# A change to a kernel

A Trainium2 kernel in Tile for eight cores. Each change is traced through the code before it is run; then its result is given, and at the end why.

## The inputs

From the reference program:

~~~python
kernel_name = 'mk_conv_preact_d1_conv_nchw256_e681e6'
_drawn_inputs = setup_float32
def setup_float32(seed: int = 0):
    np.random.seed(seed)
    _w = jnp.asarray
    def _rec_inputs():
        import jax
        import jax.numpy as jnp
        _gk = jax.random.key(0)
        x = 1.508e-05 + 1 * jax.random.normal(jax.random.fold_in(_gk, 1), (4, 256, 256, 256), jnp.float32)
        return x
    x = _rec_inputs()
    def _L0_conv_setup():
        import jax, jax.numpy as jnp
        import numpy as np
        N = 4
        C = 256
        H = 256
        W = 256
        P = 32
        W_GRAD = 0.5
        W_ACT = 0.5
        PROP = 0.5
        def _grad_mag(x):
            n, c, h, w = x.shape
            xf = x.reshape(n * c, 1, h, w)
            gx = jnp.array([[[[-1.0, 0.0, 1.0]]]], dtype=x.dtype)
            gy = jnp.array([[[[-1.0], [0.0], [1.0]]]], dtype=x.dtype)
            dn = ('NCHW', 'OIHW', 'NCHW')
            ex = jax.lax.conv_general_dilated(xf, gx, (1, 1), ((0, 0), (1, 1)), dimension_numbers=dn)
            ey = jax.lax.conv_general_dilated(xf, gy, (1, 1), ((1, 1), (0, 0)), dimension_numbers=dn)
            return (jnp.abs(ex) + jnp.abs(ey)).reshape(n, c, h, w)
        key = jax.random.key(0)
        x = jax.random.normal(key, (N, C, H, W), dtype=jnp.float32)
        return {'x': x}
    _L0_conv_all = _L0_conv_setup()
    _L0_conv_in = {k: v for k, v in _L0_conv_all.items() if k in ()}
    del _L0_conv_all
    return {
        "x": x,
    }
def setup_float32(seed=0):
    import zlib
    import numpy as np
    out = dict(_drawn_inputs(seed))
    spreads = {}
    factors = {}
    for name, (base, spread) in spreads.items():
        noise = np.random.default_rng([zlib.crc32(name.encode()), seed]).standard_normal(out[name].shape)
        drawn = base * np.exp(spread * noise) if base else spread * noise
        out[name] = jnp.asarray(drawn.astype(out[name].dtype))
    for name, factor in factors.items():
        out[name] = (out[name] * factor).astype(out[name].dtype)
    return out
def setup_inputs():
    return {k: jnp.asarray(v).astype(jnp.bfloat16) for k, v in setup_float32(0).items()}
~~~

## The kernel

This version passes the check below.

~~~python
from contextlib import ExitStack
import numpy as np
from concourse import mybir, bass
from concourse.libnrt import get_dma_mask_from_physical, PhysicalAddress, logical_to_physical_core_id
BF = mybir.dt.bfloat16
F32 = mybir.dt.float32
OP = mybir.AluOpType
AF = mybir.ActivationFunctionType
AX = mybir.AxisListType
ET = mybir.EngineType
N, C, H, W = 4, 256, 256, 256
NCORE = 8
SLOTS = 4
NRING = 3
NWARM = 12
NEL = 8 * H * W
TINY = -1e-37
def input_shard_spec():
    return {}
def _consts():
    p = np.arange(128)
    c, hs = p // 16, p % 16
    h2, c2, pr2 = p // 64, (p // 8) % 8, p % 8
    cols = {}
    m64 = np.arange(64)
    pair = ((c[:, None] == m64 // 8) & ((hs // 2)[:, None] == m64 % 8)).astype(np.float32)
    cols["pair"] = pair
    cols["pos"] = 0.5 * pair
    cols["neg"] = -0.5 * pair
    cols["sht"] = ((p[:, None] == p[None, :] - 1) & (hs[None, :] != 0)).astype(np.float32)
    cols["shb"] = ((p[:, None] == p[None, :] + 1) & (hs[None, :] != 15)).astype(np.float32)
    nb1 = sum(v.shape[1] for v in cols.values())
    for h in range(2):
        cols[f"exp{h}"] = (
            (h2[:, None] == h) & (c2[:, None] == c[None, :]) & (pr2[:, None] == (hs // 2)[None, :])
        ).astype(np.float32)
    cols["idx"] = np.broadcast_to(np.arange(256, dtype=np.float32), (128, 256)).copy()
    nb = sum(v.shape[1] for v in cols.values())
    cols["edge"] = np.stack([hs == 0, hs == 15], 1).astype(np.float32)
    cols["dsel"] = ((h2 * 8 + c2)[:, None] == np.arange(16)[None, :]).astype(np.float32)
    cols["prsel"] = (pr2[:, None] == np.arange(8)[None, :]).astype(np.float32)
    cols["rep8"] = ((p[:, None] < 8) & (p[:, None] == pr2[None, :])).astype(np.float32)
    eye = np.eye(128, dtype=np.float32)
    cols["i25"], cols["ihp"], cols["ihn"] = -2.5 * eye, 0.5 * eye, -0.5 * eye
    k8 = np.arange(8)
    cols["cvec"] = np.broadcast_to(1024.0 + 32.0 * ((k8 == 0) | (k8 == 7)), (128, 8)).astype(np.float32)
    off, o = {}, 0
    for k, v in cols.items():
        off[k] = (o, o + v.shape[1])
        o += v.shape[1]
    arr = np.concatenate(list(cols.values()), 1).astype(np.float32)
    cab = np.zeros((8, 128, 2), np.float32)
    for r in range(8):
        for q in range(2):
            cab[r, :, q] = 32 * r + 16 * q + 8 * h2 + c2
    return arr, off, nb1, nb, cab
def kernel(tc, ins, outs):
    nc = tc.nc
    x, out = ins["x"], outs[0]
    groups = [list(range(8))]
    arr, off, nb1, nb, cab = _consts()
    bfa = arr[:, :nb].astype(mybir.dt.np(BF))
    cbt = nc.inline_tensor(np.ascontiguousarray(bfa[:, :nb1]), name="cbt")
    cbt2 = nc.inline_tensor(np.ascontiguousarray(bfa[:, nb1:]), name="cbt2")
    cft = nc.inline_tensor(np.ascontiguousarray(arr[:, nb:]), name="cft")
    cabt = nc.inline_tensor(cab, name="cabt")
    pid = nc.sync.partition_id()
    with ExitStack() as es:
        P = lambda name, bufs: es.enter_context(tc.sbuf_pool(name=name, bufs=bufs))
        PS = lambda name, bufs: es.enter_context(tc.psum_pool(name=name, bufs=bufs))
        cp = P("cp", 1)
        xp = P("xp", 8)
        mp = P("mp", 2)
        rp = P("rp", NRING)
        gp_ = P("gp", 1)
        sp = P("sp", 2)
        kp = P("kp", 2)
        psA, psX, psM, psR = PS("psA", 2), PS("psX", 2), PS("psM", 2), PS("psR", 2)
        es.enter_context(tc.manual_schedule())
        def load(n, s):
            xt = xp.tile([128, 16, W], BF, name="xt")
            nc.sync.dma_start(
                out=xt[:].rearrange("p r w -> p (r w)"),
                in_=x[n, bass.ds(pid * 32 + 8 * s, 8)].rearrange("c (hs r) w -> (c hs) (r w)", r=16),
                cond=None if n < 2 else (pid != 0),
            )
            return xt
        junk = cp.tile([128, 16 * W], BF, name="junk")
        nc.gpsimd.memset(junk[:, 0:512], 1.0)
        inv = cp.tile([128, 128], F32, name="inv")
        nc.gpsimd.memset(inv[:], 1.0 / NEL)
        warm = cp.tile([128, 1], F32, name="warm")
        nc.scalar.activation(warm[:], inv[:, 0:1], AF.Sqrt)
        cb = cp.tile([128, nb1], BF, name="cb")
        nc.scalar.dma_start(out=cb[:], in_=cbt[:, :])
        xts = {0: [load(0, s) for s in range(4)]}
        cf = cp.tile([128, arr.shape[1] - nb], F32, name="cf")
        nc.sync.dma_start(out=cf[:], in_=cft[:, :])
        xts[1] = [load(1, s) for s in range(2)]
        cb2 = cp.tile([128, nb - nb1], BF, name="cb2")
        nc.sync.dma_start(out=cb2[:], in_=cbt2[:, :])
        cabs = cp.tile([128, 2], F32, name="cabs")
        nc.sync.dma_start(out=cabs[:], in_=cabt[bass.ds(pid, 1), :, :].rearrange("a p q -> (a p) q"))
        xts[1] += [load(1, s) for s in range(2, 4)]
        B = lambda k: cb[:, off[k][0]:off[k][1]] if off[k][1] <= nb1 else cb2[:, off[k][0] - nb1:off[k][1] - nb1]
        Fc = lambda k: cf[:, off[k][0] - nb:off[k][1] - nb]
        wps = psR.tile([128, 2, 256], F32, name="R")
        for i in range(NWARM):
            nc.tensor.matmul(wps[0:64], junk[:, 0:64], junk[:, 0:512], start=True, stop=True)
        tie = cp.tile([128, 2, 256], BF, name="tie")
        sums = []
        for q in range(2):
            t = cp.tile([128, 4], F32, name=f"sums{q}")
            nc.gpsimd.memset(t[:], 0.0)
            sums.append(t)
        def mmseq(seq):
            for o, wk, r, st, sp_ in seq:
                nc.tensor.matmul(o, B(wk), r, start=st, stop=sp_, skip_group_check=True)
        def zipped(a, b):
            r = []
            for i in range(max(len(a), len(b))):
                r += a[i:i + 1] + b[i:i + 1]
            mmseq(r)
        def scores(n):
            st = {"sv": []}
            mine = kp.tile([8, 2, 128], F32, name="mine")
            pr = []
            for q in range(2):
                pr.append(dict(
                    acc=psA.tile([128, 2, W], F32, name="acc"), xs=psX.tile([128, 2, W], F32, name="xs"),
                    xsb=kp.tile([128, 2, W], F32, name="xsb"), sums=sums[q]))
            half = lambda s: (64 * (s % 2), 64 * (s % 2) + 64)
            def sq(s):
                nc.scalar.activation(junk[:], xts[n][s][:].rearrange("p r w -> p (r w)"), AF.Square,
                                     accum_out=pr[s // 2]["sums"][:, 2 + s % 2:3 + s % 2])
            def xc(s):
                lo, hi = half(s)
                d = pr[s // 2]
                nc.scalar.activation(d["xsb"][lo:hi], d["xs"][lo:hi], AF.Copy, accum_out=d["sums"][lo:hi, s % 2:s % 2 + 1])
            def xs_mm(s):
                lo, hi = half(s)
                return [(pr[s // 2]["xs"][lo:hi], "pair", xts[n][s][:, 2 * j:2 * j + 2, :], j == 0, j == 7) for j in range(8)]
            def mx(s):
                xt = xts[n][s]
                t = mp.tile([128, 16, W], BF, name="m")
                nc.vector.tensor_tensor(t[:, :, 0:254], xt[:, :, 0:254], xt[:, :, 2:256], OP.max)
                lo, hi = half(s)
                A = pr[s // 2]["acc"][lo:hi]
                return [(A[:, :, 1:255], "pair", t[:, 2 * j:2 * j + 2, 0:254], j == 0, False) for j in range(8)]
            def my(s):
                xt = xts[n][s]
                t = mp.tile([128, 16, W], BF, name="m")
                nc.vector.tensor_tensor(t[:, 1:15, :], xt[:, 0:14, :], xt[:, 2:16, :], OP.max)
                lo, hi = half(s)
                A = pr[s // 2]["acc"][lo:hi]
                return [(A, "pair", t[:, 1 + 2 * j:3 + 2 * j, :], False, False) for j in range(7)]
            def stats_mm(q):
                d = pr[q]
                stp = psM.tile([128, 512], F32, name="psm")
                nc.tensor.matmul(stp[:, 0:4], inv[:], d["sums"][:], start=True, stop=True)
                d["stp"] = stp
            def stats(q):
                d = pr[q]
                mv = kp.tile([128, 4], F32, name="mv")
                nc.vector.tensor_copy(mv[:], d["stp"][:, 0:4])
                em = kp.tile([128, 2, 2], F32, name="em")
                nc.vector.tensor_tensor(em[:], mv[:, 0:2].unsqueeze(2).broadcast_to([128, 2, 2]),
                                        Fc("edge").unsqueeze(1).broadcast_to([128, 2, 2]), OP.mult)
                nv = kp.tile([128, 2], F32, name="nv")
                nc.vector.tensor_tensor(nv[:], mv[:, 0:2], mv[:, 0:2], OP.mult)
                nc.vector.tensor_tensor(nv[:], mv[:, 2:4], nv[:], OP.subtract)
                nc.vector.tensor_scalar(nv[:], nv[:], 0.0, 1e-5, OP.max, OP.add)
                d["mv"], d["em"], d["nv"] = mv, em, nv
            def shift(s):
                shp = psM.tile([128, 512], F32, name="psm")
                xt = xts[n][s]
                nc.tensor.matmul(shp[:, 0:256], B("sht"), xt[:, 15, :], start=True, stop=True)
                nc.tensor.matmul(shp[:, 256:512], B("shb"), xt[:, 0, :], start=True, stop=True)
                return shp
            def halo(s, shp):
                d = pr[s // 2]
                hal = sp.tile([128, 2, W], BF, name="hal")
                for e in range(2):
                    nc.scalar.activation(hal[:, e, :], shp[:, 256 * e:256 * e + 256], AF.Identity,
                                         bias=d["em"][:, s % 2, e:e + 1])
                return hal
            def sqrt(q):
                d = pr[q]
                sd = kp.tile([128, 2], F32, name="sd")
                nc.scalar.activation(sd[:], d["nv"][:], AF.Sqrt)
                d["sd"] = sd
            def ed(s, hal):
                xt = xts[n][s]
                t = sp.tile([128, 2, W], BF, name="ed")
                nc.vector.tensor_tensor(t[:], hal[:], xt[:, 1:15:13, :], OP.max)
                lo, hi = half(s)
                A = pr[s // 2]["acc"][lo:hi]
                return [(A, "pair", t[:], False, False), (A, "pos", xt[:, 0:16:15, :], False, False),
                        (A, "neg", hal[:], False, False)]
            def mm(s):
                xt = xts[n][s]
                t = mp.tile([128, 16, W], BF, name="m")
                nc.vector.tensor_scalar(t[:], xt[:], pr[s // 2]["mv"][:, s % 2:s % 2 + 1], None, OP.max)
                lo, hi = half(s)
                A = pr[s // 2]["acc"][lo:hi]
                return ([(A, "pair", t[:, 2 * j:2 * j + 2, :], False, False) for j in range(8)]
                        + [(A[:, :, 0:256:255], "pair", t[:, 2 * j:2 * j + 2, 1:255:253], False, j == 7) for j in range(8)])
            def patch_sums(q):
                A, xsb = pr[q]["acc"], pr[q]["xsb"]
                blk = lambda t: t[:].rearrange("p a (k w) -> p a k w", k=8)
                for o, wk, r in (
                    (A[:], "i25", xsb[:]),
                    (blk(A)[:, :, :, 0:32:31], "ihp", blk(xsb)[:, :, :, 0:32:31]),
                    (A[:, :, 32:225:32], "ihn", xsb[:, :, 31:224:32]),
                    (A[:, :, 31:224:32], "ihn", xsb[:, :, 32:225:32]),
                ):
                    nc.tensor.matmul(o, Fc(wk), r, start=False, stop=False, skip_group_check=True)
            def pretail(q):
                d = pr[q]
                mv = d["mv"]
                sv = kp.tile([128, 2, 4], F32, name=f"sv{q}")
                m16 = sp.tile([128, 2], BF, name="m16")
                nc.vector.tensor_copy(m16[:], mv[:, 0:2])
                nc.vector.reciprocal(sv[:, :, 0], d["sd"][:])
                nc.vector.scalar_tensor_tensor(sv[:, :, 1], mv[:, 0:2], -1.0, sv[:, :, 0], OP.mult, OP.mult)
                nc.vector.scalar_tensor_tensor(sv[:, :, 2], m16[:], -1.0, sv[:, :, 0], OP.mult, OP.mult)
                nc.vector.tensor_scalar(sv[:, :, 3], sv[:, :, 0], 2.0, None, OP.mult)
                st["sv"].append(sv)
                mP = kp.tile([128, 2], F32, name="mP")
                for h in range(2):
                    nc.vector.tensor_copy(mP[64 * h:64 * h + 64, :], sv[64 * h:64 * h + 64, h, 2:4])
                t1 = kp.tile([128, 8], F32, name="t1")
                nc.vector.tensor_scalar(t1[:], Fc("cvec"), mP[:, 0:1], None, OP.mult)
                d["t1"], d["mP"] = t1, mP
            def tail(q):
                d = pr[q]
                r1 = sp.tile([128, 8], F32, name="r1")
                nc.vector.tensor_reduce(r1[:], d["acc"][:].rearrange("p a (k w) -> p k a w", k=8), AX.XY, OP.add)
                S = kp.tile([128, 8], F32, name=f"S{q}")
                nc.vector.scalar_tensor_tensor(S[:], r1[:], d["mP"][:, 1:2], d["t1"][:], OP.mult, OP.add)
                st[f"S{q}"] = S
                rd = sp.tile([128, 16, 8], F32, name="rd")
                nc.vector.tensor_tensor(
                    rd[:], S[:].unsqueeze(1).broadcast_to([128, 16, 8]),
                    Fc("dsel").unsqueeze(2).broadcast_to([128, 16, 8]), OP.mult)
                gp = psM.tile([128, 512], F32, name="psm")
                nc.tensor.matmul(gp[0:8, 0:128], Fc("prsel"), rd[:].rearrange("p a b -> p (a b)"), start=True, stop=True)
                nc.scalar.copy(mine[:, q, :], gp[0:8, 0:128])
            sq(0)
            mmseq(xs_mm(0))
            xc(0)
            mmseq(mx(0))
            g = my(0)
            sq(1)
            zipped(xs_mm(1), g)
            xc(1)
            stats_mm(0)
            g = mx(1)
            sq_early = n > 0
            if sq_early:
                sq(2)
            zipped(xs_mm(2), g)
            mmseq(my(1))
            stats(0)
            sh0, sh1 = shift(0), shift(1)
            hal0, hal1 = halo(0, sh0), halo(1, sh1)
            sqrt(0)
            if not sq_early:
                sq(2)
            xc(2)
            sq(3)
            zipped(xs_mm(3), mx(2))
            xc(3)
            mmseq(my(2))
            patch_sums(0)
            g = ed(0, hal0)
            mmseq(g + mm(0))
            g = ed(1, hal1)
            mmseq(g + mm(1))
            pretail(0)
            mmseq(mx(3))
            stats_mm(1)
            mmseq(my(3))
            stats(1)
            sh2, sh3 = shift(2), shift(3)
            hal2, hal3 = halo(2, sh2), halo(3, sh3)
            sqrt(1)
            patch_sums(1)
            if n == 0:
                for q in range(2):
                    nc.vector.tensor_scalar(tie[:, q, :], B("idx"), cabs[:, q:q + 1], TINY, OP.is_lt, OP.mult)
            g = ed(2, hal2)
            mmseq(g + mm(2))
            g = ed(3, hal3)
            mmseq(g + mm(3))
            pretail(1)
            tail(0)
            tail(1)
            st["mine"] = mine
            return st
        def exchange(st):
            every = cp.tile([8, NCORE, 256], F32, name=f"every")
            with tc.collective(replica_groups=groups, shared_outs=[every[:]], sems=1) as cc:
                (rs,) = cc.sems
                inc = cc.remote_dma_broadcast_einops(
                    every[:], st["mine"][:].rearrange("p a b -> p (a b)"), remote_sem=rs, repeat="R p f -> S p R f")
                cc.wait_inc(rs, inc, acquire=[every[:]])
            st["every"] = every
        def apply(n, st):
            ev = st["every"][:].rearrange("p r (c k) -> p k (r c)", k=8)
            cnt = kp.tile([128, 2, 8], F32, name="cnt")
            jr = sp.tile([128, 256], BF, name="jr")
            mk = kp.tile([128, 2, 8], BF, name="mk")
            Rs = mp.tile([128, 8, 256], F32, name="m")
            def rank(q, k, src):
                nc.vector.scalar_tensor_tensor(jr[:], src, st[f"S{q}"][:, k:k + 1], tie[:, q, :],
                                               OP.subtract, OP.is_gt, accum_out=cnt[:, q, k:k + 1])
            def coef(q):
                sv = st["sv"][q]
                nc.vector.tensor_scalar(mk[:, q, :], cnt[:, q, :], 127.5, None, OP.is_lt)
                ep = psM.tile([128, 512], F32, name="psm")
                ab = kp.tile([128, 2, 2, 8], F32, name=f"ab{q}")
                for h in range(2):
                    nc.tensor.matmul(ep[:, 8 * h:8 * h + 8], B(f"exp{h}"), mk[:, q, :], start=True, stop=True)
                for h in range(2):
                    e = ep[:, 8 * h:8 * h + 8]
                    nc.vector.tensor_scalar(ab[:, h, 0, :], e, sv[:, h, 0:1], 1.0, OP.mult, OP.add)
                    nc.vector.tensor_scalar(ab[:, h, 1, :], e, sv[:, h, 1:2], None, OP.mult)
                return ab
            def affine(s, ab, act):
                xt, h = xts[n][s], s % 2
                for k in range(8):
                    v = xt[:, :, 32 * k:32 * k + 32]
                    if act:
                        nc.scalar.activation(v, v, AF.Identity, scale=ab[:, h, 0, k:k + 1], bias=ab[:, h, 1, k:k + 1])
                    else:
                        nc.vector.tensor_scalar(v, v, ab[:, h, 0, k:k + 1], ab[:, h, 1, k:k + 1], OP.mult, OP.add)
            for k2 in range(4):
                R = psR.tile([128, 2, 256], F32, name="R")
                nc.tensor.matmul(R[:], Fc("rep8")[0:8, :], ev[:, 2 * k2:2 * k2 + 2, :], start=True, stop=True)
                nc.scalar.copy(Rs[:, 2 * k2:2 * k2 + 2, :], R[:])
                for kk in range(2):
                    rank(0, 2 * k2 + kk, R[:, kk, :])
            ab = coef(0)
            affine(0, ab, False)
            affine(1, ab, True)
            for k in range(8):
                rank(1, k, Rs[:, k, :])
            ab = coef(1)
            affine(2, ab, False)
            affine(3, ab, False)
        def own_store(n, s):
            nc.sync.dma_start(
                out=out[n, 8 * s:8 * s + 8].rearrange("c (hs r) w -> (c hs) (r w)", r=16),
                in_=xts[n][s][:].rearrange("p r w -> p (r w)"), cond=(pid == 0))
        def round_(n, s, hf):
            recv = rp.tile([128, 7, 8 * W], BF, name="recv")
            src = xts[n][s]
            k = 8 * n + 2 * s + hf
            with tc.collective(replica_groups=groups, shared_outs=[recv[:]], sems=2,
                               alternate_barrier_sems=True, stream=f"ring{k % NRING}") as cc:
                rs, ls = cc.sems
                for arm in tc.SwitchCoreId([ET.Pool], n=128):
                    r = arm.logical % 8
                    base = arm.logical - r
                    if r == 0:
                        cc.wait_entry_barrier(synchronizes=[])
                        tot = sum(
                            bin(get_dma_mask_from_physical(logical_to_physical_core_id(base + t), int(arm))).count("1")
                            for t in range(1, 8))
                        cc.wait_inc(rs, tot, acquire=[recv[:]])
                    else:
                        tp = logical_to_physical_core_id(base)
                        pa = PhysicalAddress.from_phys(tp)
                        mask = get_dma_mask_from_physical(int(arm), tp)
                        piece = src[:, 8 * hf:8 * hf + 8, :]
                        cc.remote_dma(
                            recv[:, r - 1, :], piece.rearrange("p r w -> p (r w)"),
                            remote_sem=rs, local_sem=ls, pid=pa.pnc, routing_id=pa.rid, dma_engine_mask=mask)
                        cc.wait_inc(ls, bin(mask).count("1"), acquire_for_writing=[piece],
                                    block_collective=k >= 8 * N - 4)
            ov = out[n].rearrange("(r s c) (hs f rr) w -> r s f (c hs) (rr w)", r=8, s=4, hs=16, f=2)
            nc.sync.dma_start(
                out=ov[1:8, s, hf].rearrange("r p e -> p r e"), in_=recv[:], cond=(pid == 0))
        def stage(n, s):
            stg = gp_.tile([128, 16 * W], BF, name="stg")
            nc.sync.dma_start(out=stg[:], in_=x[n, 8 * s:8 * s + 8].rearrange("c (hs r) w -> (c hs) (r w)", r=16),
                              cond=(pid == 1 + s % 3))
            return stg
        def feed(n, s, stg):
            xt = xts[n][s]
            with tc.collective(replica_groups=groups, shared_outs=[xt[:]], sems=1,
                               alternate_barrier_sems=True, stream="feed") as cc:
                (rs,) = cc.sems
                for arm in tc.SwitchCoreId([ET.Pool], n=128):
                    r = arm.logical % 8
                    base = arm.logical - r
                    f = 1 + s % 3
                    if r == f:
                        tp = logical_to_physical_core_id(base)
                        pa = PhysicalAddress.from_phys(tp)
                        cc.remote_dma(xt[:].rearrange("p r w -> p (r w)"), stg[:], remote_sem=rs,
                                      pid=pa.pnc, routing_id=pa.rid,
                                      dma_engine_mask=get_dma_mask_from_physical(int(arm), tp))
                    else:
                        cc.wait_entry_barrier(synchronizes=[])
                        if r == 0:
                            mask = get_dma_mask_from_physical(logical_to_physical_core_id(base + f), int(arm))
                            cc.wait_inc(rs, bin(mask).count("1"), acquire=[xt[:]])
        sts = {0: scores(0)}
        exchange(sts[0])
        apply(0, sts[0])
        sts[1] = scores(1)
        due = None
        for s in range(SLOTS):
            own_store(0, s)
        for n in range(N):
            for s in range(SLOTS):
                if n:
                    own_store(n, s)
                round_(n, s, 0)
                round_(n, s, 1)
                nxt = None
                if n + 2 < N:
                    xts.setdefault(n + 2, []).append(load(n + 2, s))
                if due:
                    feed(*due)
                    if due[1] == SLOTS - 1:
                        sts[due[0]] = scores(due[0])
                    due = None
                if n + 2 < N:
                    due = (n + 2, s, stage(n + 2, s))
                if s == 2 and n + 1 < N:
                    exchange(sts[n + 1])
                    apply(n + 1, sts[n + 1])
~~~

## The check

Each version is built for the chip and then run in the instruction-level simulator with its race detector on. The run must end, and the outputs must be finite and agree with the reference within bounds. A version can fail by a data race, a semaphore race, a deadlock, NaN or inf, wrong values, a read of memory that it has not written, or a refusal by the build. The simulator fills memory that was never written with NaN and refuses most reads of bytes that still belong to an earlier tile. Tile gives a tile its slot at its first write; tiles of one tag take their slots in the order in which the code first writes them, while other ready work may be reordered; a deadlock over slots is found when the kernel is built.

## Change 1, to the kernel above

~~~diff
--- before.py
+++ after.py
@@ -11,7 +11,8 @@
 N, C, H, W = 4, 256, 256, 256
 NCORE = 8
 SLOTS = 4
-NRING = 3
+NB = 5
+STEPS = 16 * N
 NWARM = 12
 NEL = 8 * H * W
 TINY = -1e-37
@@ -69,16 +70,23 @@
         P = lambda name, bufs: es.enter_context(tc.sbuf_pool(name=name, bufs=bufs))
         PS = lambda name, bufs: es.enter_context(tc.psum_pool(name=name, bufs=bufs))
         cp = P("cp", 1)
-        xp = P("xp", 8)
         mp = P("mp", 2)
-        rp = P("rp", NRING)
         gp_ = P("gp", 1)
         sp = P("sp", 2)
         kp = P("kp", 2)
-        psA, psX, psM, psR = PS("psA", 2), PS("psX", 2), PS("psM", 2), PS("psR", 2)
+        psA, psX, psM = PS("psA", 2), PS("psX", 4), PS("psM", 2)
         es.enter_context(tc.manual_schedule())
+        X = [[cp.tile([128, 16, W], BF, name=f"x{b}{s}") for s in range(SLOTS)] for b in range(2)]
+        recv = [cp.tile([128, 7, 4 * W], BF, name=f"recv{b}") for b in range(NB)]
+        every = [cp.tile([8, NCORE, 256], F32, name=f"every{b}") for b in range(2)]
+        cc = es.enter_context(tc.collective(
+            replica_groups=groups, sems=2 * NB + N + 3 + 1 + 2 * SLOTS,
+            shared_outs=[t[:] for t in recv + every + X[0] + X[1]]))
+        slots = list(cc.sems)
+        take = lambda k: [slots.pop(0) for _ in range(k)]
+        data, cred, exs, sent, csent, fed = take(NB), take(NB), take(N), take(3), take(1)[0], take(2 * SLOTS)
         def load(n, s):
-            xt = xp.tile([128, 16, W], BF, name="xt")
+            xt = X[n % 2][s]
             nc.sync.dma_start(
                 out=xt[:].rearrange("p r w -> p (r w)"),
                 in_=x[n, bass.ds(pid * 32 + 8 * s, 8)].rearrange("c (hs r) w -> (c hs) (r w)", r=16),
@@ -104,7 +112,7 @@
         xts[1] += [load(1, s) for s in range(2, 4)]
         B = lambda k: cb[:, off[k][0]:off[k][1]] if off[k][1] <= nb1 else cb2[:, off[k][0] - nb1:off[k][1] - nb1]
         Fc = lambda k: cf[:, off[k][0] - nb:off[k][1] - nb]
-        wps = psR.tile([128, 2, 256], F32, name="R")
+        wps = psX.tile([128, 2, W], F32, name="X")
         for i in range(NWARM):
             nc.tensor.matmul(wps[0:64], junk[:, 0:64], junk[:, 0:512], start=True, stop=True)
         tie = cp.tile([128, 2, 256], BF, name="tie")
@@ -127,7 +135,7 @@
             pr = []
             for q in range(2):
                 pr.append(dict(
-                    acc=psA.tile([128, 2, W], F32, name="acc"), xs=psX.tile([128, 2, W], F32, name="xs"),
+                    acc=psA.tile([128, 2, W], F32, name="acc"), xs=[None, None],
                     xsb=kp.tile([128, 2, W], F32, name="xsb"), sums=sums[q]))
             half = lambda s: (64 * (s % 2), 64 * (s % 2) + 64)
             def sq(s):
@@ -136,10 +144,12 @@
             def xc(s):
                 lo, hi = half(s)
                 d = pr[s // 2]
-                nc.scalar.activation(d["xsb"][lo:hi], d["xs"][lo:hi], AF.Copy, accum_out=d["sums"][lo:hi, s % 2:s % 2 + 1])
+                nc.scalar.activation(d["xsb"][lo:hi], d["xs"][s % 2][lo:hi], AF.Copy, accum_out=d["sums"][lo:hi, s % 2:s % 2 + 1])
             def xs_mm(s):
                 lo, hi = half(s)
-                return [(pr[s // 2]["xs"][lo:hi], "pair", xts[n][s][:, 2 * j:2 * j + 2, :], j == 0, j == 7) for j in range(8)]
+                t = psX.tile([128, 2, W], F32, name="X")
+                pr[s // 2]["xs"][s % 2] = t
+                return [(t[lo:hi], "pair", xts[n][s][:, 2 * j:2 * j + 2, :], j == 0, j == 7) for j in range(8)]
             def mx(s):
                 xt = xts[n][s]
                 t = mp.tile([128, 16, W], BF, name="m")
@@ -254,22 +264,19 @@
             sq(1)
             zipped(xs_mm(1), g)
             xc(1)
-            stats_mm(0)
             g = mx(1)
-            sq_early = n > 0
-            if sq_early:
-                sq(2)
+            sq(2)
             zipped(xs_mm(2), g)
             mmseq(my(1))
+            stats_mm(0)
+            sh0, sh1 = shift(0), shift(1)
+            g = mx(2)
             stats(0)
-            sh0, sh1 = shift(0), shift(1)
             hal0, hal1 = halo(0, sh0), halo(1, sh1)
             sqrt(0)
-            if not sq_early:
-                sq(2)
             xc(2)
             sq(3)
-            zipped(xs_mm(3), mx(2))
+            zipped(xs_mm(3), g)
             xc(3)
             mmseq(my(2))
             patch_sums(0)
@@ -278,13 +285,13 @@
             g = ed(1, hal1)
             mmseq(g + mm(1))
             pretail(0)
+            stats_mm(1)
+            sh2, sh3 = shift(2), shift(3)
             mmseq(mx(3))
-            stats_mm(1)
-            mmseq(my(3))
             stats(1)
-            sh2, sh3 = shift(2), shift(3)
             hal2, hal3 = halo(2, sh2), halo(3, sh3)
             sqrt(1)
+            mmseq(my(3))
             patch_sums(1)
             if n == 0:
                 for q in range(2):
@@ -296,22 +303,23 @@
             pretail(1)
             tail(0)
             tail(1)
+            if n == 0:
+                for i in range(NWARM):
+                    wp = psX.tile([128, 2, W], F32, name="X") if i == 0 else wp
+                    nc.tensor.matmul(wp[0:64], junk[:, 0:64], junk[:, 0:512], start=True, stop=True)
             st["mine"] = mine
             return st
-        def exchange(st):
-            every = cp.tile([8, NCORE, 256], F32, name=f"every")
-            with tc.collective(replica_groups=groups, shared_outs=[every[:]], sems=1) as cc:
-                (rs,) = cc.sems
-                inc = cc.remote_dma_broadcast_einops(
-                    every[:], st["mine"][:].rearrange("p a b -> p (a b)"), remote_sem=rs, repeat="R p f -> S p R f")
-                cc.wait_inc(rs, inc, acquire=[every[:]])
-            st["every"] = every
+        def exchange(n, st):
+            ev = every[n % 2]
+            inc = cc.remote_dma_broadcast_einops(
+                ev[:], st["mine"][:].rearrange("p a b -> p (a b)"), remote_sem=exs[n], repeat="R p f -> S p R f")
+            cc.wait_inc(exs[n], inc, acquire=[ev[:]])
+            st["every"] = ev
         def apply(n, st):
             ev = st["every"][:].rearrange("p r (c k) -> p k (r c)", k=8)
             cnt = kp.tile([128, 2, 8], F32, name="cnt")
             jr = sp.tile([128, 256], BF, name="jr")
             mk = kp.tile([128, 2, 8], BF, name="mk")
-            Rs = mp.tile([128, 8, 256], F32, name="m")
             def rank(q, k, src):
                 nc.vector.scalar_tensor_tensor(jr[:], src, st[f"S{q}"][:, k:k + 1], tie[:, q, :],
                                                OP.subtract, OP.is_gt, accum_out=cnt[:, q, k:k + 1])
@@ -327,109 +335,109 @@
                     nc.vector.tensor_scalar(ab[:, h, 0, :], e, sv[:, h, 0:1], 1.0, OP.mult, OP.add)
                     nc.vector.tensor_scalar(ab[:, h, 1, :], e, sv[:, h, 1:2], None, OP.mult)
                 return ab
-            def affine(s, ab, act):
+            def affine(s, ab, ks, act):
                 xt, h = xts[n][s], s % 2
-                for k in range(8):
+                for k in ks:
                     v = xt[:, :, 32 * k:32 * k + 32]
                     if act:
                         nc.scalar.activation(v, v, AF.Identity, scale=ab[:, h, 0, k:k + 1], bias=ab[:, h, 1, k:k + 1])
                     else:
                         nc.vector.tensor_scalar(v, v, ab[:, h, 0, k:k + 1], ab[:, h, 1, k:k + 1], OP.mult, OP.add)
+            Rt = []
             for k2 in range(4):
-                R = psR.tile([128, 2, 256], F32, name="R")
+                R = psX.tile([128, 2, W], F32, name="X")
                 nc.tensor.matmul(R[:], Fc("rep8")[0:8, :], ev[:, 2 * k2:2 * k2 + 2, :], start=True, stop=True)
-                nc.scalar.copy(Rs[:, 2 * k2:2 * k2 + 2, :], R[:])
-                for kk in range(2):
-                    rank(0, 2 * k2 + kk, R[:, kk, :])
-            ab = coef(0)
-            affine(0, ab, False)
-            affine(1, ab, True)
-            for k in range(8):
-                rank(1, k, Rs[:, k, :])
-            ab = coef(1)
-            affine(2, ab, False)
-            affine(3, ab, False)
+                Rt.append(R)
+            for q in range(2):
+                for k in range(8):
+                    rank(q, k, Rt[k // 2][:, k % 2, :])
+                ab = coef(q)
+                for s, cut in ((2 * q, 6), (2 * q + 1, 3)):
+                    affine(s, ab, range(cut), False)
+                    affine(s, ab, range(cut, 8), True)
         def own_store(n, s):
             nc.sync.dma_start(
                 out=out[n, 8 * s:8 * s + 8].rearrange("c (hs r) w -> (c hs) (r w)", r=16),
                 in_=xts[n][s][:].rearrange("p r w -> p (r w)"), cond=(pid == 0))
-        def round_(n, s, hf):
-            recv = rp.tile([128, 7, 8 * W], BF, name="recv")
-            src = xts[n][s]
-            k = 8 * n + 2 * s + hf
-            with tc.collective(replica_groups=groups, shared_outs=[recv[:]], sems=2,
-                               alternate_barrier_sems=True, stream=f"ring{k % NRING}") as cc:
-                rs, ls = cc.sems
-                for arm in tc.SwitchCoreId([ET.Pool], n=128):
-                    r = arm.logical % 8
-                    base = arm.logical - r
-                    if r == 0:
+        def target(arm, base, to):
+            tp = logical_to_physical_core_id(base + to)
+            pa = PhysicalAddress.from_phys(tp)
+            return dict(pid=pa.pnc, routing_id=pa.rid), get_dma_mask_from_physical(int(arm), tp)
+        bits = lambda m: [i for i in range(16) if m >> i & 1]
+        piece = lambda k: xts[k // 16][k // 4 % 4][:, 4 * (k % 4):4 * (k % 4) + 4, :]
+        def step(k, feed=None):
+            b = k % NB
+            for arm in tc.SwitchCoreId([ET.Pool], n=128):
+                r = arm.logical % 8
+                base = arm.logical - r
+                if r == 0:
+                    if k >= NB:
+                        rel = [recv[b][:]] + ([X[feed[0] % 2][feed[1]][:]] if feed else [])
+                        for t in range(1, 8):
+                            to, mask = target(arm, base, t)
+                            cc.remote_sem_update(cred[b], **to, dma_engine_mask=1 << bits(mask)[t % len(bits(mask))],
+                                                 release=rel, local_sem=csent)
+                    else:
                         cc.wait_entry_barrier(synchronizes=[])
-                        tot = sum(
-                            bin(get_dma_mask_from_physical(logical_to_physical_core_id(base + t), int(arm))).count("1")
-                            for t in range(1, 8))
-                        cc.wait_inc(rs, tot, acquire=[recv[:]])
-                    else:
-                        tp = logical_to_physical_core_id(base)
-                        pa = PhysicalAddress.from_phys(tp)
-                        mask = get_dma_mask_from_physical(int(arm), tp)
-                        piece = src[:, 8 * hf:8 * hf + 8, :]
-                        cc.remote_dma(
-                            recv[:, r - 1, :], piece.rearrange("p r w -> p (r w)"),
-                            remote_sem=rs, local_sem=ls, pid=pa.pnc, routing_id=pa.rid, dma_engine_mask=mask)
-                        cc.wait_inc(ls, bin(mask).count("1"), acquire_for_writing=[piece],
-                                    block_collective=k >= 8 * N - 4)
-            ov = out[n].rearrange("(r s c) (hs f rr) w -> r s f (c hs) (rr w)", r=8, s=4, hs=16, f=2)
+                    tot = sum(len(bits(get_dma_mask_from_physical(logical_to_physical_core_id(base + t), int(arm))))
+                              for t in range(1, 8))
+                    cc.wait_inc(data[b], tot, acquire=[recv[b][:]])
+                    if feed:
+                        mask = get_dma_mask_from_physical(logical_to_physical_core_id(base + 1), int(arm))
+                        cc.wait_inc(fed[4 * (feed[0] % 2) + feed[1]], len(bits(mask)), acquire=[X[feed[0] % 2][feed[1]][:]])
+                else:
+                    to, mask = target(arm, base, 0)
+                    if k >= 3:
+                        cc.wait_inc(sent[k % 3], len(bits(mask)), block_collective=True)
+                        nc.gpsimd.keepalive_nop([nc.gpsimd.lower_ap(piece(k - 3))])
+                    if k >= NB:
+                        cc.wait_inc(cred[b], 1, block_collective=True)
+                    cc.remote_dma(recv[b][:, r - 1, :], piece(k).rearrange("p r w -> p (r w)"), remote_sem=data[b],
+                                  local_sem=sent[k % 3], dma_engine_mask=mask, **to)
+                    if feed and r == 1:
+                        cc.remote_dma(X[feed[0] % 2][feed[1]][:].rearrange("p r w -> p (r w)"), feed[2][:],
+                                      remote_sem=fed[4 * (feed[0] % 2) + feed[1]], dma_engine_mask=mask, **to)
+            n, s, qt = k // 16, k // 4 % 4, k % 4
+            ov = out[n].rearrange("(r s c) (hs f rr) w -> r s f (c hs) (rr w)", r=8, s=4, hs=16, f=4)
             nc.sync.dma_start(
-                out=ov[1:8, s, hf].rearrange("r p e -> p r e"), in_=recv[:], cond=(pid == 0))
+                out=ov[1:8, s, qt].rearrange("r p e -> p r e"), in_=recv[b][:], cond=(pid == 0))
         def stage(n, s):
             stg = gp_.tile([128, 16 * W], BF, name="stg")
             nc.sync.dma_start(out=stg[:], in_=x[n, 8 * s:8 * s + 8].rearrange("c (hs r) w -> (c hs) (r w)", r=16),
-                              cond=(pid == 1 + s % 3))
-            return stg
-        def feed(n, s, stg):
-            xt = xts[n][s]
-            with tc.collective(replica_groups=groups, shared_outs=[xt[:]], sems=1,
-                               alternate_barrier_sems=True, stream="feed") as cc:
-                (rs,) = cc.sems
-                for arm in tc.SwitchCoreId([ET.Pool], n=128):
-                    r = arm.logical % 8
-                    base = arm.logical - r
-                    f = 1 + s % 3
-                    if r == f:
-                        tp = logical_to_physical_core_id(base)
-                        pa = PhysicalAddress.from_phys(tp)
-                        cc.remote_dma(xt[:].rearrange("p r w -> p (r w)"), stg[:], remote_sem=rs,
-                                      pid=pa.pnc, routing_id=pa.rid,
-                                      dma_engine_mask=get_dma_mask_from_physical(int(arm), tp))
-                    else:
-                        cc.wait_entry_barrier(synchronizes=[])
-                        if r == 0:
-                            mask = get_dma_mask_from_physical(logical_to_physical_core_id(base + f), int(arm))
-                            cc.wait_inc(rs, bin(mask).count("1"), acquire=[xt[:]])
+                              cond=(pid == 1))
+            return (n, s, stg)
         sts = {0: scores(0)}
-        exchange(sts[0])
+        exchange(0, sts[0])
         apply(0, sts[0])
         sts[1] = scores(1)
-        due = None
         for s in range(SLOTS):
             own_store(0, s)
-        for n in range(N):
-            for s in range(SLOTS):
-                if n:
-                    own_store(n, s)
-                round_(n, s, 0)
-                round_(n, s, 1)
-                nxt = None
-                if n + 2 < N:
-                    xts.setdefault(n + 2, []).append(load(n + 2, s))
-                if due:
-                    feed(*due)
-                    if due[1] == SLOTS - 1:
-                        sts[due[0]] = scores(due[0])
-                    due = None
-                if n + 2 < N:
-                    due = (n + 2, s, stage(n + 2, s))
-                if s == 2 and n + 1 < N:
-                    exchange(sts[n + 1])
-                    apply(n + 1, sts[n + 1])
+        staged = stage(2, 0)
+        for k in range(STEPS):
+            n, s, qt = k // 16, k // 4 % 4, k % 4
+            if n and qt == 0:
+                own_store(n, s)
+            j = (k - 8) // 4
+            feed = None
+            if k >= 8 and qt == 0 and j < 8:
+                feed = staged
+            step(k, feed)
+            if feed:
+                staged = stage(2 + (j + 1) // 4, (j + 1) % 4) if j < 7 else None
+                if j % 4 == 3:
+                    sts[2 + j // 4] = scores(2 + j // 4)
+            i = (k - 6) // 4
+            if k >= 6 and qt == 2 and i < 8:
+                xts.setdefault(2 + i // 4, []).append(load(2 + i // 4, i % 4))
+            if k % 16 == 10 and n + 1 < N:
+                exchange(n + 1, sts[n + 1])
+                apply(n + 1, sts[n + 1])
+        for arm in tc.SwitchCoreId([ET.Pool], n=128):
+            r = arm.logical % 8
+            base = arm.logical - r
+            if r == 0:
+                cc.wait_inc(csent, 7 * (STEPS - NB), block_collective=True)
+            else:
+                mask = target(arm, base, 0)[1]
+                for k in range(STEPS - 3, STEPS):
+                    cc.wait_inc(sent[k % 3], len(bits(mask)), block_collective=True)
~~~

### Trace

Step 1. Hunks in order.
- Constants: `NRING` goes; `NB = 5`, `STEPS = 64` arrive.
- Pools: `xp`, `rp`, `psR` go; `psX` has 4 buffers. `X` (8 tiles), `recv` (5) and `every` (2) become fixed tiles of `cp`. One collective holds 26 semaphores.
- `load` writes `X[n % 2][s]`; `wps` uses tag `X`.
- `xs` becomes one PSUM tile per slot.
- `scores`: `stats_mm`, `shift`, `mx(2)`, `my(3)` move; warm matmuls are added at the end for n = 0.
- `exchange`: `every[n % 2]`, `exs[n]`. `apply`: `Rs` goes, four R tiles stay live, and `affine` is split between VectorE and ScalarE.
- `round_` and `feed` become `step` with credits; `stage` is always on core 1. The main loop has 64 steps and a tail of waits.

Step 2. Space. PSUM is psA 2 + psX 4 + psM 2 = 8 banks, each tile 2 KiB, exactly full. In SBUF, recv goes from 3 × 28672 = 86016 to 5 × 14336 = 71680 bytes per partition, `every` from 8192 to 16384, and X stays 65536. The sum shrinks by 6144. Semaphores: 5 + 5 + 4 + 3 + 1 + 8 = 26, equal to `2 * NB + N + 3 + 1 + 2 * SLOTS`.

Step 3. Does tag `X` deadlock with four slots? First-write order is wps 0, scores(0) 1–4, wp 5, R 6–9, scores(1) 10–13. Tile 4 needs wps, which has only earlier PE writes. Tile 5 needs tile 1, read by `xc(0)`. R tiles 6, 7, 8 need tiles 2, 3, 4, all read by `xc`; tile 9 needs wp. Tile 10 needs R0, last read by `rank(1, 1, ...)`. PE work needed on the way there, the `exp` matmuls of `coef(0)`, stands before tile 10 in PE order. No cycle arises.

Step 4. Tag `psm`, two slots: stp0, sh0, sh1, stp1, sh2, sh3. Now sh1 is written before `stats(0)` in the code and needs stp0 freed by `nc.vector.tensor_copy(mv[:], d["stp"][:, 0:4])`. On VectorE that copy follows only `g = mx(2)`, whose `m` slot was held by mx(1); mx(1)'s matmuls precede `stats_mm(0)` on PE. The copy therefore runs and PE resumes. For q = 1, sh3 needs stp1's copy, behind the mx(3) max on VectorE; its `m` slot was mm(0)'s, whose matmuls precede `stats_mm(1)`. The mx(3) matmuls come after sh3 but nothing before the copy needs them. Closed.

Step 5. Accumulation order. `mx(s)` has `j == 0` as start, with `my`, `patch_sums`, `ed` and `mm` after it. For s = 3: mx(3), my(3), then `patch_sums(1)`, which needs both halves started; both are. Halves lie on partitions 0–63 and 64–127, so each start clears only its own quadrants, as the Trainium skill's PSUM page states. `stats_mm(0)` reads four columns of sums written by sq(0), sq(1), xc(0), xc(1), all earlier. The xs tile is read only on `[lo:hi]`, the half that was written. The warm matmuls read `junk`, holding finite squares, and their result has no reader.

Step 6. `apply`. `rank` has one PSUM input (R) and SBUF `tie`, legal for VectorE. `affine` covers k in range(6) + range(6, 8), or range(3) + range(3, 8): each column block once.

Step 7. Does a load overwrite a piece still being sent? At step k ≥ 3 a sender waits `sent[k % 3]` for step k − 3, then issues `keepalive_nop` on `piece(k - 3)`. `load(2, 0)` is issued after step 6; steps 0–3 read X[0][0], and their nops stand at steps 3, 4, 5, 6. `load(2, 3)` after k = 18: steps 12–15, nops 15–18. `load(3, 0)` after k = 22: steps 16–19, last nop 22. The bound is exact each time and holds. The nop follows a blocking wait on the same queue, so its dispatch already implies the send has finished.

Step 8. recv and credits. b = k % 5. Steps 0–4 have no credit; the tiles are fresh. At k = 5 core 0 updates `cred[0]` with `release=[recv[0]]`, after the store of step 0. A sender at step 5 waits `cred[0]` by 1. Can a fast sender's step-5 increments meet the step-0 wait on `data[0]`? The credit follows the store, which follows the full step-0 count from all seven. No. `cred[b]` is raised again only after the matching data landed, which follows the sender's wait. At the end, `csent` has 59 steps × 7 = 413 increments, equal to `7 * (STEPS - NB)`. The final sent waits cover steps 61, 62, 63.

Step 9. Feeds. j = (k − 8) / 4: k = 8 feeds (2,0), k = 20 (2,3), k = 24 (3,0), k = 36 (3,3). Each k ≥ 5, so the credit carries X in `rel`. On core 0, X[0][s] is last read by `own_store(0, s)` before the loop; X[1][s] by `own_store(1, s)` at 16 + 4s, before the feed at 24 + 4s. Eight `fed` semaphores are used once each. scores(2) runs after step 20, with its last load at 18; scores(3) after 36, last load at 34. The staged tile is reloaded on core 1 right after its feed, whose `remote_dma` has no `local_sem`. The earlier code also reloaded at once, core 1 feeding (2,3) then staging (3,0), but inside a collective that had closed. How the builder tracks that source read is not printed, and the Trainium skill does not say. This one stays open.

Step 10. `every` is reused without a credit: could core A's exchange(2) overwrite `every[0]` before core B's apply(0) has read it? A's `mine` for n = 2 follows A's PE work of apply(1), which awaits `exs[1]` from all. B's exchange(1) follows B's tail matmul in scores(1), behind its R matmuls of apply(0); matmuls complete in program order, per the Trainium skill's TensorE page. Ordered. The same chain protects the two `mine` slots.

Step 11. Hang? exchange(2) stands after step 26 on every core; a sender reaches it with credits up to 26, which need core 0's stores up to step 21 only. `own_store(2, 0)` at k = 32 waits on apply(2) but stands behind those stores. `wait_entry_barrier` is called in steps 0–4 within one collective; whether a repeat is harmless is not shown. exchange(0) already passes entry before them.

Step 12. Addresses. `piece(k)` is 4 rows × 256 = 1024 elements = `4 * W`. `ov` with f = 4 maps row hs·16 + 4f + rr, matching rows `4 * (k % 4)` of a 16-row strip.

Step 13. Weighing. No certain fault was met. The riskiest new access is the reload of X over sends, closed by `nc.gpsimd.keepalive_nop([nc.gpsimd.lower_ap(piece(k - 3))])` after the blocking wait. What remains open is the staged source and the repeated entry barrier, a race or a hang if either breaks. The forecast is a pass.

Verdict before the run: it passes the check (chance of passing: 66 in 100).

### Result

The version passed the check.

## Why change 1 passed

A near version failed with a semaphore race:

~~~text
concourse.bass_interp.WorkerRaceCondition: Worker process crashed during simulation: 1 (exit code 1)
Worker 1 raised bass_rust.SemaphoreRace: core 1 (I-13638) increments semaphore 119:collective_18_88 from 16 to 32 and is ordered neither after PE (I-72535)'s wait for it >= 16 nor after core 1 (I-3853) (incremented it to 16), which that wait counted: on hardware it may land first and be what that wait saw instead.
~~~

From that version to this one:

~~~diff
--- before.py
+++ after.py
@@ -81,9 +81,9 @@
         every = [cp.tile([8, NCORE, 256], F32, name=f"every{b}") for b in range(2)]
         cc = es.enter_context(tc.collective(
-            replica_groups=groups, sems=2 * NB + N + 3 + 1 + SLOTS,
+            replica_groups=groups, sems=2 * NB + N + 3 + 1 + 2 * SLOTS,
             shared_outs=[t[:] for t in recv + every + X[0] + X[1]]))
         slots = list(cc.sems)
         take = lambda k: [slots.pop(0) for _ in range(k)]
-        data, cred, exs, sent, csent, fed = take(NB), take(NB), take(N), take(3), take(1)[0], take(SLOTS)
+        data, cred, exs, sent, csent, fed = take(NB), take(NB), take(N), take(3), take(1)[0], take(2 * SLOTS)
         def load(n, s):
             xt = X[n % 2][s]
@@ -385,5 +385,5 @@
                     if feed:
                         mask = get_dma_mask_from_physical(logical_to_physical_core_id(base + 1), int(arm))
-                        cc.wait_inc(fed[feed[1]], len(bits(mask)), acquire=[X[feed[0] % 2][feed[1]][:]])
+                        cc.wait_inc(fed[4 * (feed[0] % 2) + feed[1]], len(bits(mask)), acquire=[X[feed[0] % 2][feed[1]][:]])
                 else:
                     to, mask = target(arm, base, 0)
@@ -397,5 +397,5 @@
                     if feed and r == 1:
                         cc.remote_dma(X[feed[0] % 2][feed[1]][:].rearrange("p r w -> p (r w)"), feed[2][:],
-                                      remote_sem=fed[feed[1]], dma_engine_mask=mask, **to)
+                                      remote_sem=fed[4 * (feed[0] % 2) + feed[1]], dma_engine_mask=mask, **to)
             n, s, qt = k // 16, k // 4 % 4, k % 4
             ov = out[n].rearrange("(r s c) (hs f rr) w -> r s f (c hs) (rr w)", r=8, s=4, hs=16, f=4)
~~~

The place most easily broken is the feed semaphore. Core 1 sends `feed` for (2, s) at step 8 + 4s and for (3, s) at step 24 + 4s.

Core 0's `cc.wait_inc(fed[...], ...)` has no `block_collective`, so it only declares a count. Later readers of `X[n % 2][s]` do the waiting, such as PE in `scores(2)`. The credit before the second feed carries `release` of `recv[b]` and `X[1][s]`, and neither orders it after the PE reads of `X[0][s]`. Core 1 does not wait for the first feed's landing either.

In the near version both feeds raised `fed[feed[1]]`. The message shows that: core 1 raises one semaphore from 16 to 32, ordered neither after PE's wait for 16 nor after core 1's own increment to 16. Of the tiles that core 1 fills on another core, PE reads only `every` and X, and each `exs` slot serves a single exchange; the semaphore is therefore a `fed` one, and the two increments are the feeds (3, s) and (2, s) of one s.

`fed[4 * (feed[0] % 2) + feed[1]]`, with `take(2 * SLOTS)`, gives each of the eight feeds its own semaphore, raised once, so no later increment can stand in. The deciding rule is the message's. The DMA page agrees: one semaphore per in-flight slot. The kernel before the change opened a separate collective for each feed, with its own `rs` and an entry barrier.

The trace in hindsight. The forecast was right. Step 9 decided it with "Eight `fed` semaphores are used once each", but it did not ask what two uses would do: the `release` of the credit for (3, s) does not cover PE's wait on `X[0][s]`. Step 13 ranked the piece reload as riskiest instead.



In the simulator the pass settles the doubts left open over the staged source and the repeated entry barrier; a chip was not run. Step 11's "exchange(0) already passes entry" rested on builder behaviour that is not printed.

To carry over. When per-transfer collectives are merged into one with fixed semaphores, list every reuse of a remotely raised slot and check that the second sender's increment is ordered after the wait on the first count or after the increments that this wait counted. A credit that releases a different buffer does not by itself give either order.
